# A change to a kernel

A Trainium2 kernel in Tile. Each change is traced through the code before it is run; then its result is given, and at the end why.

## The inputs

From the reference program:

~~~python
kernel_name = 'mk_gps_d2_gnn_r16_a85ec9'
~~~

The reference program's inputs, by name, type and shape:

~~~text
x: float32 [3125, 256]
src: int32 [100000]
dst: int32 [100000]
L0_gnn_W: float32 [256, 256]
L0_gnn_b: float32 [256]
L0_gnn_bn_w: float32 [256]
L0_gnn_bn_b: float32 [256]
L0_mix_Wq: float32 [4, 256, 256]
L0_mix_Wk: float32 [4, 256, 256]
L0_mix_Wv: float32 [4, 256, 256]
L0_mix_Wo: float32 [4, 256, 256]
L0_mix_bo: float32 [4, 256]
L0_mix_ln1_g: float32 [4, 256]
L0_mix_ln1_b: float32 [4, 256]
L0_mix_W1: float32 [4, 256, 1024]
L0_mix_b1: float32 [4, 1024]
L0_mix_W2: float32 [4, 1024, 256]
L0_mix_b2: float32 [4, 256]
L0_mix_ln2_g: float32 [4, 256]
L0_mix_ln2_b: float32 [4, 256]
L0_ffn_W_gat: float32 [256, 16]
L0_ffn_att_src: float32 [4, 4]
L0_ffn_att_dst: float32 [4, 4]
L0_ffn_b_gat: float32 [16]
L0_ffn_ln_gamma: float32 [16]
L0_ffn_ln_beta: float32 [16]
L0_ffn_W1: float32 [4, 256, 512]
L0_ffn_b1: float32 [4, 512]
L0_ffn_W2: float32 [4, 512, 256]
L0_ffn_b2: float32 [4, 256]
L0_ffn_edge_index: int32 [2, 65536]
L1_gnn_W1a: float32 [256, 512]
L1_gnn_b1a: float32 [512]
L1_gnn_W1b: float32 [512, 512]
L1_gnn_b1b: float32 [512]
L1_gnn_W2a: float32 [512, 512]
L1_gnn_b2a: float32 [512]
L1_gnn_W2b: float32 [512, 256]
L1_gnn_b2b: float32 [256]
L1_gnn_eps1: float32 []
L1_gnn_eps2: float32 []
L1_mix_Wqkv: float32 [1536, 256]
L1_mix_Wout: float32 [256, 512]
L1_mix_bout: float32 [256]
L1_ffn_gamma: float32 [256]
L1_ffn_beta: float32 [256]
L1_ffn_Wr: float32 [256, 8]
L1_ffn_br: float32 [8]
L1_ffn_W1: float32 [8, 256, 512]
L1_ffn_b1: float32 [8, 512]
L1_ffn_W2: float32 [8, 512, 256]
L1_ffn_b2: float32 [8, 256]
~~~

## The kernel

This version passes the check below. Parts that the changes do not touch are left out, as marked.

~~~python
from contextlib import ExitStack
import concourse.bass as bass
import concourse.tile as tile
from concourse import mybir
from concourse.masks import make_identity
from concourse._compat import with_exitstack
F32 = mybir.dt.float32
BF16 = mybir.dt.bfloat16
I32 = mybir.dt.int32
AF = mybir.ActivationFunctionType
OP = mybir.AluOpType
AX = mybir.AxisListType
PSUM = bass.MemoryType.PSUM
DRAM = bass.MemoryType.DRAM
P = 128
N = 3125
D = 256
NT = 25
NG = 7
# ... lines 20 to 24 left out
NST = (2 * N + EX * (SLOT - 1)) // SLOT
# ... lines 26 to 36 left out
WIDE = 8
TAIL = 2 * WIDE
ALONE = 12 * WIDE
HELD = 8
PACE = 1.05
COLS = 32
CLR = 3056
# ... lines 44 to 65 left out
def tile_gps(ctx: ExitStack, tc: tile.TileContext, a, out):
    nc = tc.nc
    V, S, G, T = nc.vector, nc.scalar, nc.gpsimd, nc.tensor
    const = ctx.enter_context(tc.tile_pool(name="const", bufs=1))
    small = ctx.enter_context(tc.tile_pool(name="small", bufs=2))
    work = ctx.enter_context(tc.tile_pool(name="work", bufs=2))
    dram = ctx.enter_context(tc.tile_pool(name="dram", bufs=1, space=DRAM))
    def ctile(shape, name, dt=F32):
        return const.tile(shape, dt, name=name, tag=name)
    ident = ctile([P, P], "ident")
    make_identity(nc, ident)
# ... lines 77 to 97 left out
    xs = ctile([P, NT, D], "xs")
    xn_d = dram.tile([N, D], F32, name="xn_d")
    xf_d = dram.tile([P, 2, N], F32, name="xf_d")
    AT = dram.tile([P * CLR * 25], F32, name="AT")
    A1 = dram.tile([P * CLR * 25], BF16, name="A1")
    C2 = dram.tile([P * CLR * 25], F32, name="C2")
# ... lines 104 to 108 left out
    AT2 = AT[0:NN].rearrange("(r c) -> r c", c=N)
    A12 = A1[0:NN].rearrange("(r c) -> r c", c=N)
    C22 = C2[0:NN].rearrange("(r c) -> r c", c=N)
    def rsqrt(var, r, shape):
        k = 1
        for s in shape:
            k *= s
        def t_(nm, dt=F32):
            return small.tile([P, k], dt, name=nm, tag=f"{nm}_{k}")
        v, h, y, z = t_("rs_v"), t_("rs_h", I32), t_("rs_y"), t_("rs_z")
        vv = v[:r]
        if len(shape) == 2:
            vv = vv.rearrange("p (a b) -> p a b", a=shape[0])
        V.tensor_scalar(vv, var, EPS, None, op0=OP.add)
        V.tensor_scalar(h[:r], v[:r].bitcast(I32), 1, None, op0=OP.logical_shift_right)
        V.tensor_scalar(y[:r].bitcast(I32), h[:r], -1.0, 1597463007.0, op0=OP.mult, op1=OP.add)
        for _ in range(3):
            V.scalar_tensor_tensor(z[:r], y[:r], -0.5, y[:r], op0=OP.mult, op1=OP.mult)
            V.tensor_tensor(z[:r], z[:r], v[:r], op=OP.mult)
            V.scalar_tensor_tensor(y[:r], z[:r], 1.5, y[:r], op0=OP.add, op1=OP.mult)
        return y
    def ln_stats(xaps, r):
        k = len(xaps)
        mv = small.tile([P, 4, 2], F32, name="ln_mv", tag="ln_mv")
        for j, x in enumerate(xaps):
            st = small.tile([P, 6], F32, name="ln_st", tag="ln_st", bufs=4)
            V.bn_stats(st[:r], x)
            V.bn_aggr(mv[:r, j, :], st[:r])
        rstd = rsqrt(mv[:r, :k, 1], r, [k])
# ... lines 138 to 147 stand in the diff
    def transposed(ps, outT, naps, r, g=None, b=None, tag="tr", bufs=2):
        n = (len(naps) - 1) * P + r
        for c in range(2):
            p = ps.tile([P, 512], F32, name="tr", tag=tag, bufs=bufs)
            for j, x in enumerate(naps):
                T.transpose(p[:, j * P:j * P + r], x[:, c * P:(c + 1) * P], ident[:r, :r])
            if g is not None:
                S.activation(outT[:, c, :n], p[:, :n], AF.Identity, scale=g[c], bias=b[c])
            elif c:
                S.activation(outT[:, c, :n], p[:, :n], AF.Copy)
            else:
                V.tensor_copy(outT[:, c, :n], p[:, :n])
    def load_rows(dst, src, g, eng=None):
        eng = eng or nc.sync
        ts = tiles_of(g)
        if len(ts) == 4:
            eng.dma_start(dst, src[512 * g:512 * (g + 1), :].rearrange("(t p) d -> p t d", p=P))
        else:
            eng.dma_start(dst[:LAST, 0, :], src[512 * g:N, :])
    def store_rows(dst, src, g):
        ts = tiles_of(g)
        if len(ts) == 4:
            nc.sync.dma_start(dst[512 * g:512 * (g + 1), :].rearrange("(t p) d -> p t d", p=P), src)
        else:
            nc.sync.dma_start(dst[512 * g:N, :], src[:LAST, 0, :])
    def add_bias(p, r, row):
        T.matmul(p, lhsT=ones_row[0:1, :r], rhs=row, start=False, stop=True)
    def experts_hidden(ps, pool, w1, xT, n, nhb, bias, bufs=10):
        hid = []
        for hb in range(nhb):
# ... lines 178 to 182 left out
            S.activation(h[:, :n], ph[:, :n], AF.Gelu, bias=bias[hb])
            hid.append(h)
        return hid
    def chunks_of(used):
        out = [([1], False), ([WIDE - 1], False)] + [([WIDE], False)] * (HELD - 2)
        out += [([WIDE, WIDE], False)] * ((ALONE - WIDE * (HELD - 1)) // (2 * WIDE))
# ... lines 189 to 195 left out
    def keys(ep, ps, src, dst, n_edges, by_src, tag):
        rows, rest = n_edges // P, n_edges % P
        used = rows + (rest > 0)
        width = sum(sum(ws) for ws, _ in chunks_of(used)) if by_src else used
        nb = -(-width // P)
        key = ep.tile([P, nb * P], F32, name=f"key{tag}", tag=f"key{tag}")
        flat = dram.tile([nb * P * P], F32, name=f"keys_{tag}")
        with tc.tile_pool(name=f"eload{tag}", bufs=1) as lp:
            si = lp.tile([P, nb, P], I32, name=f"si{tag}", tag=f"si{tag}")
            di = lp.tile([P, nb, P], I32, name=f"di{tag}", tag=f"di{tag}")
            full, part = rows // P, rows % P
# ... lines 207 to 209 left out
            for t, s in ((si, src), (di, dst)):
                nc.sync.dma_start(t[:, :full, :], s[0:full * P * P].rearrange("(b r q) -> r b q", r=P, q=P))
                if part:
                    nc.sync.dma_start(t[:part, full, :], s[full * P * P:rows * P].rearrange("(r q) -> r q", q=P))
                if rest:
                    nc.sync.dma_start(t[part:part + 1, full, :rest],
                                      s[rows * P:n_edges].rearrange("(o f) -> o f", o=1))
            sf = lp.tile([P, nb, P], F32, name=f"sf{tag}", tag=f"sf{tag}")
            df = lp.tile([P, nb, P], F32, name=f"df{tag}", tag=f"df{tag}")
            kf = lp.tile([P, nb, P], F32, name=f"kf{tag}", tag=f"kf{tag}")
            V.tensor_scalar(sf, si, float(N - 1), None, op0=OP.min)
            V.tensor_copy(df, di)
            if by_src:
                V.scalar_tensor_tensor(kf, sf, float(N), df, op0=OP.mult, op1=OP.add)
            else:
                V.scalar_tensor_tensor(kf, df, float(N), sf, op0=OP.mult, op1=OP.add)
            V.tensor_scalar(df, df, float(N) - 0.5, BAD, op0=OP.is_gt, op1=OP.mult)
            V.tensor_tensor(kf, kf, df, op=OP.add)
            nc.sync.dma_start(flat.rearrange("(b r q) -> r b q", r=P, q=P), kf)
            for b in range(nb):
                p = ps.tile([P, P], F32, name="kt", tag="kt", bufs=2)
                T.transpose(p, kf[:, b, :], ident)
                V.tensor_copy(key[:, b * P:(b + 1) * P], p)
        return key, width, used, flat
    def split_rows(r):
        return [(0, r)] if r % 16 == 0 else [(0, r - r % 16), (r - r % 16, r)]
    class Edges:
        after = mybir.DependencyInfo(mybir.DependencyClass.Sync, mybir.DependencyReason.DATA)
        order = mybir.DependencyInfo(mybir.DependencyClass.NoSync, mybir.DependencyReason.DATA)
        def __init__(self, ep, w_before, dump, key, width, used, rows, mat, tag):
            self.ep, self.w_before, self.dump = ep, w_before, dump
            self.key, self.used, self.rows = key, used, rows
            self.flat = mat.rearrange("(n o) -> n o", o=1)
            self.val = ep.tile([P, width], F32, name=f"val{tag}", tag=f"val{tag}")
# ... lines 244 to 249 stand in the diff
            w = c1 - c0
            if w <= 0:
                return
            val, idx = self.val[:, c0:c1], self.idx[:, c0:c1]
            for c in range(c0, c1, win):
                k = min(win, c1 - c)
                if win == TAIL:
                    yield from self.prepare_tail(c, k)
                    self.made = c + k
                    if c + k < c1:
                        yield
# ... lines 261 to 269 stand in the diff
                    junk = ep.tile([P, WIDE * P], BF16, name="junk", tag="junk", bufs=2)
                    u = (WIDE - 1 - j) * P
                    V.scalar_tensor_tensor(junk[:, :k * P], self.kr[:, at:at + k * P], key[:, c + j:c + j + 1],
                                           self.w_before[:, u:u + k * P], op0=OP.is_equal, op1=OP.mult,
                                           accum_out=self.val[:, c + j:c + j + 1])
                self.made = c + k
                if c + k < c1 and (k > PAIR or (c + k - c0) % WIDE == 0):
                    yield
            kc = key[:, c0:c0 + w]
            dump = self.dump
            sel = small.tile([P, COLS], F32, name="e_sel", tag="e_sel")
            rel = small.tile([P, COLS], F32, name="e_rel", tag="e_rel")
            V.tensor_scalar(sel[:, :w], kc, float(NN), None, op0=OP.is_lt)
            V.scalar_tensor_tensor(sel[:, :w], val, BEFORE, sel[:, :w], op0=OP.is_lt, op1=OP.mult)
            V.tensor_tensor(rel[:, :w], kc, dump[:, :w], op=OP.subtract)
            V.tensor_tensor(rel[:, :w], rel[:, :w], sel[:, :w], op=OP.mult)
            V.tensor_tensor(idx, rel[:, :w], dump[:, :w], op=OP.add)
            yield
        def prepare_tail(self, c, k):
            ep, key = self.ep, self.key
            halves = [(h, min(WIDE, k - h)) for h in range(0, k, WIDE)]
            kr = []
            for h, w in halves:
                kr.append(ep.tile([P, WIDE * P], F32, name="kr", tag="kr", bufs=3))
                nc.sync.dma_start(kr[-1][:, :w * P], self.rows[(c + h) * P:(c + h + w) * P]
                                  .rearrange("(o f) -> o f", o=1).to_broadcast([P, w * P]))
            more = small.tile([P, TAIL], F32, name="e_more", tag="e_more")
            for j in range(k):
                for i, (h, w) in enumerate(halves):
                    junk = ep.tile([P, WIDE * P], BF16, name="junk", tag="junk", bufs=2)
                    if h <= j < h + WIDE:
                        u = (WIDE - 1 - (j - h)) * P
                        by = self.w_before[:, u:u + w * P]
                    else:
                        u = 0 if h < j else (2 * WIDE - 2) * P
                        by = self.w_before[:, None, u:u + P].to_broadcast([P, w, P])
                    out, kk = junk[:, :w * P], kr[i][:, :w * P]
                    if not h <= j < h + WIDE:
                        out, kk = (x.rearrange("p (b q) -> p b q", q=P) for x in (out, kk))
                    V.scalar_tensor_tensor(out, kk, key[:, c + j:c + j + 1], by, op0=OP.is_equal, op1=OP.mult,
# ... lines 310 to 314 left out
        def scatter(self, c, end, other=None):
            if c < self.used:
# ... lines 317 to 320 left out
                first, last = c == 0, c == self.used - 1
                if not first and not last:
                    for o in self.started:
                        tc.declare_no_dep(s.ins, o.ins, reason="no index twice in a window")
                if not first:
# ... lines 326 to 333 left out
    def both(ea, eb, clear_b):
        chunks = chunks_of(ea.used)
        for i, (ws, paired) in enumerate(chunks):
            if i == 0:
                for hs, _ in chunks[:HELD]:
                    yield from ea.prepare(sum(hs), hs[0])
                c = 0
            elif i >= HELD:
                c = ea.made
                yield from ea.prepare(sum(ws), ws[0])
            col = eb.made
            if paired:
                yield from eb.prepare(PAIR * len(ws), PAIR)
                for _ in clear_b:
                    pass
            for w in ws:
                ea.queued = []
                for j in range(w):
                    ea.scatter(c + j, j == w - 1, eb)
                c += w
                eb.queued = []
                if paired:
                    for j in range(PAIR):
                        eb.scatter(col + j, j == PAIR - 1 or col + j == 0, ea)
                    col += PAIR
        while eb.made < eb.width:
            c0 = eb.made
            yield from eb.prepare(COLS, TAIL)
            for c in range(c0, eb.made):
                eb.scatter(c, (c - c0) % TAIL == TAIL - 1 or c == eb.made - 1)
    edge_stack = ExitStack()
    ep = edge_stack.enter_context(tc.tile_pool(name="ep", bufs=1, side="right"))
    with ExitStack() as st:
        zero = ep.tile([P, CLR // 4], F32, name="zero", tag="zero")
        V.memset(zero, 0.0)
        def clear(mat):
            m = mat.rearrange("(p b f) -> p b f", p=P, f=CLR // 4)
            for b in range(25):
                nc.sync.dma_start(m[:, 4 * b:4 * b + 4, :], zero[:, None, :].to_broadcast([P, 4, CLR // 4]))
                yield
        def clear_own():
            yield from clear(C2)
            own = C2[0:N * (N + 1)].rearrange("(a b c) -> a b c", b=NT, c=N + 1)[:, :, 0:1]
            nc.sync.dma_start(own, each[:N // NT, :, :])
            yield
        each = ep.tile([P, NT, 1], F32, name="each", tag="each")
        V.memset(each, 1.0)
        first, later = clear(AT), clear_own()
        def steps(it, n):
            for _ in range(n):
                next(it, None)
        steps(first, 4)
        with tc.tile_pool(name="ps_keys", bufs=1, space=PSUM) as ps:
            key_a = keys(ep, ps, a["src"], a["dst"], E0, True, "a")
            steps(first, 3)
# ... lines 389 to 395 stand in the diff
        V.memset(strip[:, 0, :], BEFORE)
        V.memset(strip[:, 1:3, :], 1.0)
        G.affine_select(out=strip[:, 1, :], in_=strip[:, 1, :], compare_op=OP.is_ge, fill=BEFORE, base=0,
                        pattern=[[-1, P]], channel_multiplier=1)
        w_before = ps.tile([P, 2048], BF16, name="w_before", tag="w_before", bufs=1)
        for b in range(2 * WIDE - 1):
            T.transpose(w_before[:, b * P:(b + 1) * P], strip[:, (b >= WIDE - 1) + (b >= WIDE), :], ident_b)
        dumpf = ep.tile([P, COLS], F32, name="dump", tag="dump")
        G.iota(dumpf, pattern=[[P, COLS]], base=NN, channel_multiplier=1, allow_small_or_imprecise_dtypes=True)
        def layer_weights(l):
            wqkv = mw.tile([P, 2, 768], F32, name="wqkv", tag="wqkv")
            nc.sync.dma_start(wqkv, a["mix_wqkv"][l])
            wo = mw.tile([P, 2, D], F32, name="wo", tag="wo")
            nc.sync.dma_start(wo, a["mix_wo"][l])
            w1 = mw.tile([P, 2, 1024], F32, name="w1", tag="w1")
            nc.sync.dma_start(w1, a["mix_w1"][l])
            w2 = mw.tile([P, 8, D], F32, name="w2", tag="w2")
            nc.sync.dma_start(w2, a["mix_w2"][l])
            rows = mw.tile([1, 2 * D], F32, name="rows", tag="rows")
            nc.sync.dma_start(rows, a["mix_rows"][l:l + 1, :])
            return wqkv, wo, w1, w2, rows
# ... lines 417 to 435 stand in the diff
            steps(later, 1)
            share += PACE * n
            while share >= 1.0:
                share -= 1.0
                next(behind, None)
        scale = 32.0 ** -0.25
        for l in range(LAYERS):
            wqkv, wo, w1, w2, rows = weights[l] if l in weights else layer_weights(l)
            kmax = mp.tile([P, D], F32, name="kmax", tag="kmax")
            for g in range(NG):
# ... lines 446 to 452 stand in the diff
                transposed(ps, hT, nx, r, [fcol("ln1_g", 2 * l + c) for c in range(2)],
                           [fcol("ln1_b", 2 * l + c) for c in range(2)])
                for j, t in enumerate(ts):
                    pqk = ps.tile([P, 512], F32, name="mm", tag="mm", bufs=2)
                    pv = ps.tile([P, D], F32, name="o", tag="o", bufs=2)
                    for k in range(2):
                        h = hT[:, k, j * P:j * P + r]
                        T.matmul(pqk[:r], lhsT=h, rhs=wqkv[:, k, 0:512], start=(k == 0), stop=(k == 1))
                    for k in range(2):
                        h = hT[:, k, j * P:j * P + r]
                        T.matmul(pv[:r], lhsT=h, rhs=wqkv[:, k, 512:768], start=(k == 0), stop=(k == 1))
                    qmax = small.tile([P, 8], F32, name="qmax", tag="qmax")
                    q3 = pqk[:r, 0:D].rearrange("p (h d) -> p h d", d=32)
                    V.tensor_reduce(qmax[:r], q3, axis=AX.X, op=OP.max)
                    V.tensor_tensor(Q[:r, t, :].rearrange("p (h d) -> p h d", d=32), q3,
                                    qmax[:r, :, None].to_broadcast([r, 8, 32]), op=OP.subtract)
                    S.activation(K[:r, t, :], pqk[:r, D:2 * D], AF.Copy)
                    S.activation(Vt[:r, t, :], pv[:r], AF.Copy)
                    if t == 0:
                        V.tensor_copy(kmax, K[:, 0, :])
                    else:
                        V.tensor_tensor(kmax[:r], kmax[:r], K[:r, t, :], op=OP.max)
                    beside()
            pt = ps.tile([P, 512], F32, name="tr", tag="tr", bufs=2)
            kmT = small.tile([P, 2], F32, name="kmT", tag="kmT")
            for c in range(2):
                T.transpose(pt[:, c * P:(c + 1) * P], kmax[:, c * P:(c + 1) * P], ident)
            V.tensor_reduce(kmT, pt[:, :D].rearrange("p (c n) -> p c n", c=2), axis=AX.X, op=OP.max)
            pb = ps.tile([P, 512], F32, name="tr", tag="tr", bufs=2)
            for c in range(2):
                T.transpose(pb[:, c * P:(c + 1) * P], kmT[:, c:c + 1].to_broadcast([P, P]), ident)
            kmb = mp.tile([P, D], F32, name="kmb", tag="kmb")
            V.tensor_copy(kmb, pb[:, :D])
            for g in range(NG):
                ts = tiles_of(g)
                r, n = rows_of(ts[-1]), len(ts)
                kg, qg = K[:r, ts[0]:ts[0] + n, :], Q[:r, ts[0]:ts[0] + n, :]
                V.tensor_tensor(kg, kg, kmb[:r, None, :].to_broadcast([r, n, D]), op=OP.subtract)
                S.activation(kg, kg, AF.Exp, scale=scale)
                S.activation(qg, qg, AF.Exp, scale=scale)
# ... lines 493 to 496 left out
                V.tensor_tensor(q3, q3, qsum[:r, :8 * n, None].to_broadcast([r, 8 * n, 32]), op=OP.mult)
            pc = ps.tile([P, 512], F32, name="mm", tag="mm", bufs=2)
            for b in range(2):
                for t in range(NT):
                    r = rows_of(t)
                    T.matmul(pc[:, b * P:(b + 1) * P], lhsT=Vt[:r, t, b * P:(b + 1) * P],
                             rhs=K[:r, t, b * P:(b + 1) * P], start=(t == 0), stop=(t == NT - 1))
            for b in range(2):
                for t in range(NT):
                    r = rows_of(t)
                    T.matmul(pc[:, D + b:D + b + 1], lhsT=K[:r, t, b * P:(b + 1) * P],
                             rhs=ones_col[:r], start=(t == 0), stop=(t == NT - 1))
            ctxT = mp.tile([P, 2, P], F32, name="ctxT", tag="ctxT")
            V.tensor_tensor(ctxT, pc[:, :D].rearrange("p (b n) -> p b n", b=2),
                            masks[32][:, None, :].to_broadcast([P, 2, P]), op=OP.mult)
            ksum = small.tile([P, 2], F32, name="ksum", tag="ksum")
            V.reciprocal(ksum, pc[:, D:D + 2])
            cw = mp.tile([P, 2, D], F32, name="cw", tag="cw")
            for b in range(2):
                po = ps.tile([P, D], F32, name="o", tag="o", bufs=2)
                T.matmul(po, lhsT=ctxT[:, b, :], rhs=wo[:, b, :], start=True, stop=True)
                V.tensor_scalar(cw[:, b, :], po, ksum[:, b:b + 1], None, op0=OP.mult)
            for g in range(NG):
                ts = tiles_of(g)
                r = rows_of(ts[-1])
                n = cols_of(g)
                qT = work.tile([P, 2, 512], F32, name="qT", tag="hT")
                transposed(ps, qT, [Q[:r, t, :] for t in ts], r)
                for j, t in enumerate(ts):
                    po = ps.tile([P, D], F32, name="o", tag="o", bufs=2)
                    for b in range(2):
                        T.matmul(po[:r], lhsT=qT[:, b, j * P:j * P + r], rhs=cw[:, b, :],
                                 start=(b == 0), stop=False)
# ... lines 530 to 536 stand in the diff
                hid = experts_hidden(ps, mp, w1, hT, n, 8, [fcol("mix_b1", 8 * l + i) for i in range(8)])
                for j, t in enumerate(ts):
                    po = ps.tile([P, D], F32, name="o", tag="o", bufs=2)
                    for hb in range(8):
                        T.matmul(po[:r], lhsT=hid[hb][:, j * P:j * P + r], rhs=w2[:, hb, :],
                                 start=(hb == 0), stop=False)
                    add_bias(po[:r], r, rows[0:1, D:2 * D])
                    V.tensor_tensor(xs[:r, t, :], xs[:r, t, :], po[:r], op=OP.add)
                    beside(2)
        for _ in behind:
            pass
    def aggregate(ps, ap, X, nfb, self_id, passes, done, most, shared):
        for groups in passes:
            c0, c1 = 512 * groups[0], min(N, 512 * (groups[-1] + 1))
            bank, acc = None, {}
            for i, g in enumerate(groups):
                if g == shared:
                    bank = ps.tile([P, nfb, P], F32, name="agb", tag="agb", bufs=1)
                for fb in range(nfb):
                    acc[fb, i] = (bank[:, fb, :] if g == shared else
                                  ps.tile([P, 512], F32, name=f"ag{fb}_{i}", tag=f"ag{fb}_{i}", bufs=1))
            for s in range(NT):
                r = rows_of(s)
                ch = ap.tile([P, 512 * 3 + cols_of(NG - 1)], F32, name="ch", tag="ch", bufs=3)
                for q0, q1 in split_rows(r):
# ... lines 562 to 584 left out
    with ExitStack() as st:
        gp = st.enter_context(tc.tile_pool(name="gnn0", bufs=1))
# ... lines 587 to 594 left out
        with tc.tile_pool(name="ps_g0", bufs=1, space=PSUM) as ps:
            def done0(i, g, fb, p, n):
                if fb:
                    S.activation(aT[:, fb, 512 * g:512 * g + n], p[:, :n], AF.Copy)
                    for hb in range(2):
                        py = ps.tile([P, 512], F32, name="py", tag="py", bufs=1)
# ... lines 601 to 603 left out
                        S.activation(yT[:, hb, 512 * g:512 * g + n], py[:, :n], AF.Identity,
                                     bias=fcol("gnn_b", hb))
# ... lines 606 to 610 left out
            aggregate(ps, gp, xn, 2, ident, [[0, 1, 2], [3, 4, 5, 6]], done0, most, NG - 1)
            V.tensor_reduce(most_p, most, axis=AX.X, op=OP.max)
        with tc.tile_pool(name="ps_g0b", bufs=1, space=PSUM) as ps:
# ... lines 614 to 616 left out
            rstd = rsqrt(mv[:, :, 1], P, [2])
# ... lines 618 to 620 left out
            V.tensor_tensor(sc, rstd, fm[:, wat:wat + 2], op=OP.mult)
            V.tensor_tensor(sh, mv[:, :, 0], sc, op=OP.mult)
            V.tensor_tensor(sh, fm[:, bat:bat + 2], sh, op=OP.subtract)
            for g in range(NG):
                ts = tiles_of(g)
                r, n = rows_of(ts[-1]), cols_of(g)
                xg = work.tile([P, 4, D], F32, name="xg", tag="rows")
                load_rows(xg, a["x"], g)
                V.tensor_tensor(xs[:r, ts[0]:ts[-1] + 1, :], xs[:r, ts[0]:ts[-1] + 1, :], xg[:r, :len(ts), :],
# ... lines 630 to 633 left out
                for j, t in enumerate(ts):
                    p = ps.tile([P, D], F32, name="trb", tag="trb", bufs=4)
                    for hb in range(2):
                        T.transpose(p[:r, hb * P:(hb + 1) * P], yT[:, hb, t * P:t * P + r], ident)
                    V.tensor_tensor(xs[:r, t, :], xs[:r, t, :], p[:r], op=OP.add)
    tc.no_sync_barrier()
    def gates(gp, s, ne, tag, nt=NT, r=P, bufs=1):
# ... lines 641 to 645 left out
        for e in range(ne):
            if e:
                V.tensor_tensor(cmp[:, :, :e], s[:, :, :e], s[:, :, e:e + 1].to_broadcast([r, nt, e]), op=OP.is_ge)
            V.tensor_tensor(cmp[:, :, e:], s[:, :, e:], s[:, :, e:e + 1].to_broadcast([r, nt, ne - e]), op=OP.is_gt)
            V.tensor_reduce(rank[:, :, e], cmp, axis=AX.X, op=OP.add)
        V.tensor_reduce(top, s, axis=AX.X, op=OP.max)
        V.tensor_tensor(cmp, s, top[:, :, None].to_broadcast([r, nt, ne]), op=OP.subtract)
        S.activation(cmp, cmp, AF.Exp)
# ... lines 654 to 656 left out
        V.tensor_reduce(top, gt, axis=AX.X, op=OP.add)
        V.reciprocal(top, top)
        V.tensor_tensor(gt, gt, top[:, :, None].to_broadcast([r, nt, ne]), op=OP.mult)
        return gt, rank
    with ExitStack() as st:
        fp = st.enter_context(tc.tile_pool(name="ffn0", bufs=1))
# ... lines 663 to 674 left out
        def experts():
            for e in range(4):
# ... lines 677 to 680 left out
                for g in range(NG):
# ... lines 682 to 687 left out
                    for j, t in enumerate(ts):
# ... lines 689 to 692 left out
                        S.activation(yo[:r, j, :], po[:r], AF.Copy)
# ... lines 694 to 697 left out
        with ExitStack() as st2:
            ps = st2.enter_context(tc.tile_pool(name="ps_gat", bufs=1, space=PSUM))
            xp = st2.enter_context(tc.tile_pool(name="experts", bufs=1))
            beside0 = experts()
            ap = st2.enter_context(tc.tile_pool(name="gatp", bufs=1))
            wgat = ap.tile([P, 2, 16], F32, name="wgat", tag="wgat")
            nc.sync.dma_start(wgat, a["w_gat"])
            for g in range(NG):
                ts = tiles_of(g)
                r = rows_of(ts[-1])
                nx = work_rows(len(ts), r)
                normed(nx, [xs[:r, t, :] for t in ts], r)
                hT = work.tile([P, 2, 512], F32, name="hT", tag="hT")
                transposed(ps, hT, nx, r)
# ... lines 712 to 718 left out
            for nm in ("att_src", "att_dst"):
                tmp = ap.tile([P, NT, 16], F32, name="atmp", tag="atmp")
                V.tensor_tensor(tmp, hg, bcast(nm)[:, None, :].to_broadcast([P, NT, 16]), op=OP.mult)
                V.tensor_reduce(att[nm].rearrange("p t h -> p (t h)"), tmp.rearrange("p t (h e) -> p (t h) e", e=4),
                                axis=AX.X, op=OP.add)
            for g in range(NG):
                p = ps.tile([P, 512], F32, name="tr", tag="tr", bufs=2)
                for j, t in enumerate(tiles_of(g)):
                    r = rows_of(t)
                    T.transpose(p[:4, j * P:j * P + r], att["att_src"][:r, t, :], ident[:r, :r])
                n = cols_of(g)
                asT = ap.tile([4, 512], F32, name="asT", tag="rowsT", bufs=2)
                S.activation(asT[:, :n], p[:4, :n], AF.Copy)
# ... lines 732 to 741 left out
            for h in range(4):
                nc.sync.dma_start(asb[:, h, :], as_d[h:h + 1, :].to_broadcast([P, N]))
# ... lines 744 to 746 left out
            ap = st2.enter_context(tc.tile_pool(name="gat0", bufs=1, reuse_waits="tile"))
            for g in range(NG):
                ts = tiles_of(g)
                for t in ts:
# ... lines 751 to 754 left out
                    for i, (c0, c1) in enumerate(((0, MID), (MID, N))):
                        w = c1 - c0
                        pen = ap.tile([P, MID], F32, name="pen", tag="pen", bufs=2)
                        S.activation(pen[:r, :w], cnt[:r, c0:c1], AF.Relu, scale=MASKED, bias=big[:r])
                        for h in range(4):
                            junk = ap.tile([P, MID], F32, name="am", tag="am", bufs=1)
                            V.tensor_tensor_reduce(out=junk[:r, :w], in0=asb[:r, h, c0:c1], in1=pen[:r, :w], scale=1.0,
# ... lines 762 to 779 left out
                for j in range(k):
                    T.transpose(p[:9, j * P:j * P + r], pq[:r, j, :], ident[:r, :r])
                pqT = rp.tile([9, 512], F32, name="pqT", tag="rowsT", bufs=2)
                S.activation(pqT[:, :n], p[:9, :n], AF.Copy)
# ... lines 784 to 786 left out
        with ExitStack() as st2:
            ps = st2.enter_context(tc.tile_pool(name="ps_gat1", bufs=1, space=PSUM))
            ap = st2.enter_context(tc.tile_pool(name="gat1", bufs=1, reuse_waits="tile"))
# ... lines 790 to 792 left out
            T.transpose(p[:1, :P], most_p, ident)
# ... lines 794 to 796 left out
            def copy_counts(after):
                b = next(copies, None) if after else None
                if b is not None:
                    d = G.dma_start(out=A1.rearrange("(p f) -> p f", p=P)[:, CLR * b:CLR * (b + 1)],
                                    in_=AT.rearrange("(p f) -> p f", p=P)[:, CLR * b:CLR * (b + 1)])
                    tc.add_manual_dep(d.ins, after.ins.name, Edges.after, reason="beside the second pass")
# ... lines 803 to 806 left out
            rows = ap.tile([4, D], F32, name="f0rows", tag="f0rows")
            nc.sync.dma_start(rows, a["f0_rows"].rearrange("o (e d) -> (o e) d", d=D))
# ... lines 809 to 812 left out
            def logits(g, s, state):
# ... lines 814 to 817 left out
                if s == 0:
                    pq = ap.tile([P, 7, 1024], F32, name="pqb", tag="pqb", bufs=2)
                    nc.sync.dma_start(pq[:, :, :n], pq_d[2:9, q0:q0 + n].rearrange("(o k) n -> o k n", o=1)
                                      .to_broadcast([P, 7, n]))
# ... lines 822 to 824 left out
                    for h in range(2):
                        for c in range(0, n, 512):
                            m = min(512, n - c)
                            T.matmul(pb[:, h, c:c + m], lhsT=ident[:2, h:h + 1].to_broadcast([2, P]),
                                     rhs=pr[:, c:c + m], start=True, stop=True)
                    state["rows"] = pq, pb
# ... lines 831 to 840 left out
                pq, pb = state["rows"]
                ex = ap.tile([P, 4, 1024], F32, name="ex", tag="ex", bufs=4)
                for h in range(4):
                    e, sc = ex[:r, h, :n], as8[:r, s, h:h + 1]
                    if h < 2:
                        S.activation(e, pq[:r, 2 + h, :n], AF.Relu, bias=sc)
                        G.tensor_tensor(e, e, pq[:r, h, :n], op=OP.add)
                    elif h == 2 and s % 2:
                        S.activation(e, pq[:r, 6, :n], AF.Relu, bias=as2[:r, s, 0:1])
# ... lines 850 to 853 left out
            def terms(g, s, ex, cd, state):
# ... lines 855 to 858 left out
                for h in (3, 0, 1, 2) if s % 2 else (2, 3, 0, 1):
                    sc = as2[:r, s, 1:2] if h == 2 and s % 2 else as6[:r, s, h:h + 1]
                    S.activation(ex[:r, h, :n], ex[:r, h, :n], AF.Exp, bias=sc)
                for c, m, some in halves(ts):
                    ct = ptile()
                    for j, t in enumerate(some):
                        q = rows_of(t)
                        T.transpose(ct[:r, j * P:j * P + q], cd[:q, t - ts[0], i * P:i * P + r], ident[:q, :q])
                    e4 = ex[:r, :, c:c + m]
                    V.scalar_tensor_tensor(e4, e4, 1.0, ct[:r, None, :m].to_broadcast([r, 4, m]), op0=OP.min, op1=OP.mult)
# ... lines 869 to 885 left out
            def weighed(g):
# ... lines 887 to 891 left out
                S.activation(num[:, :n], state["sums"][:, :n], AF.Copy)
                for c, m, some in halves(ts):
                    q = len(some)
                    yield "behind"
                    p = ptile()
                    for j in range(q):
                        T.transpose(p[:r, P * j:P * j + P], num[:, c + j * P:c + j * P + r], ident)
# ... lines 899 to 903 left out
                    V.tensor_tensor(agg[:r, some[0]:some[-1] + 1, :].rearrange("p t (h e) -> p t h e", e=4),
                                    p5[:, :, :, 0:4], den[:r, :q, :, None].to_broadcast([r, q, 4, 4]), op=OP.mult)
# ... lines 906 to 913 left out
                def brow(nm):
                    return bcast(nm)[:r, None, :].to_broadcast([r, k, 16])
                def wide_of(x, w=16):
                    return x[:, :, None].to_broadcast([r, k, w])
# ... lines 918 to 931 left out
                for _ in range(3):
# ... lines 933 to 935 left out
                    S.activation(z, z, AF.Copy, scale=-0.5, bias=1.5)
# ... lines 937 to 946 left out
                X.tensor_tensor(diff, score[:, :, None, :].to_broadcast([r, k, 4, 4]),
                                score[:, :, :, None].to_broadcast([r, k, 4, 4]), op=OP.subtract)
# ... lines 949 to 955 left out
                S.activation(cmp, cmp, AF.Exp)
# ... lines 957 to 964 left out
                def load(t):
                    y = work.tile([P, 4, D], F32, name="y", tag="rows")
# ... lines 967 to 969 left out
                def diagonals(t):
                    dg = ap.tile([P, 4, P], F32, name="dg", tag="dg", bufs=2)
                    X.tensor_tensor(dg[:r, :, :r], ident[:r, None, :r].to_broadcast([r, 4, r]),
                                    gt[:, t - ts[0], :, None].to_broadcast([r, 4, r]), op=OP.mult)
# ... lines 974 to 976 left out
                for c, m, some in halves(ts):
                    yield "behind"
                    p = ptile()
                    for j, t in enumerate(some):
                        T.transpose(p[:4, j * P:j * P + r], gt[:, t - ts[0], :], ident[:r, :r])
                    yield "ahead"
                    gT = ap.tile([4, 512], F32, name="gTs", tag="gTs")
                    S.activation(gT[:, :m], p[:4, :m], AF.Copy)
                    for j, t in enumerate(some):
                        yield "behind"
# ... lines 987 to 993 left out
                        T.matmul(po[:r, :D], lhsT=gT[:, j * P:j * P + r], rhs=rows, start=False, stop=True)
                        yield "ahead"
                        V.tensor_tensor(xs[:r, t, :], xs[:r, t, :], po[:r, :D], op=OP.add)
# ... lines 997 to 1001 left out
            for x in [(g, s) for g in (3, 0, 1, 2) for s in range(NT)] + [None]:
# ... lines 1003 to 1008 left out
                for later in terms(*x, state):
                    kept.append(later)
                    if len(kept) > 1:
                        kept.pop(0)()
                step("behind")
# ... lines 1014 to 1020 left out
    moe = ctx.enter_context(tc.tile_pool(name="moe", bufs=1))
# ... lines 1022 to 1024 left out
    V.tensor_scalar(nxt, ei, float(CAP), None, op0=OP.mult)
    def router(ps, moe):
# ... lines 1027 to 1042 left out
        def route(g):
# ... lines 1044 to 1046 left out
            nx = [rb[:r, j, :D] for j in range(k)]
            normed(nx, [xs[:r, t, :] for t in ts], r)
            normed(nx, nx, r)
            yield
            hT = work.tile([P, 2, 512], F32, name="hT", tag="hT")
            transposed(ps, hT, nx, r, [fcol("gamma", c) for c in range(2)], [fcol("beta", c) for c in range(2)], tag="mm", bufs=3)
# ... lines 1053 to 1075 left out
            for i in range(2):
# ... lines 1077 to 1081 left out
                if i == 0:
                    V.tensor_tensor(sel, oh, ei[:r, None, :].to_broadcast([r, k, EX]), op=OP.mult)
# ... lines 1084 to 1093 left out
            for j, t in enumerate(ts):
                p = ps.tile([P, 512], F32, name="mm", tag="mm", bufs=3)
                T.transpose(p[:EX, :r], gt[:, j, :], ident[:r, :r])
                gT = moe.tile([EX, P], F32, name="r_gT", tag="r_gT", bufs=2)
                S.activation(gT[:, :r], p[:EX, :r], AF.Copy)
                po = ps.tile([P, 512], F32, name="mm", tag="mm", bufs=3)
                T.matmul(po[:r, :D], lhsT=gT[:, :r], rhs=b2, start=True, stop=True)
                V.tensor_tensor(xs[:r, t, :], xs[:r, t, :], po[:r, :D], op=OP.add)
            store_rows(out, xs[:, ts[0]:ts[-1] + 1, :], g)
        return route
    def tables(tp, tag, whole, sure=None):
# ... lines 1105 to 1111 left out
        first = ttile([P, NST], "first")
# ... lines 1113 to 1117 left out
        V.tensor_scalar(nti, nti, 8, None, op0=OP.logical_shift_right)
# ... lines 1119 to 1124 left out
        V.tensor_tensor(past, num[:, :, None].to_broadcast([P, NST, EX]), cum[:, None, :].to_broadcast([P, NST, EX]),
                        op=OP.is_ge)
        V.tensor_reduce(te, past, axis=AX.X, op=OP.add)
        V.tensor_tensor(tmp, past, nt[:, None, :].to_broadcast([P, NST, EX]), op=OP.mult)
        V.tensor_reduce(first, tmp, axis=AX.X, op=OP.add)
        V.tensor_tensor(first, num, first, op=OP.subtract)
        V.scalar_tensor_tensor(off, te, float(CAP // SLOT), first, op0=OP.mult, op1=OP.add)
        V.tensor_scalar(te, te, float(EX - 1), None, op0=OP.min)
        V.tensor_tensor(tmp, te[:, :, None].to_broadcast([P, NST, EX]), ei[:, None, :].to_broadcast([P, NST, EX]),
                        op=OP.is_equal)
        if sure:
            V.tensor_tensor(past, tmp, sure["done"][:, None, :].to_broadcast([P, NST, EX]), op=OP.mult)
            V.tensor_reduce(first, past, axis=AX.X, op=OP.add)
            V.tensor_tensor(off, off, first, op=OP.add)
# ... lines 1139 to 1152 left out
        for h in range(4):
            V.tensor_tensor(past, tmp, bb[:, h, :][:, None, :].to_broadcast([P, NST, EX]), op=OP.mult)
# ... lines 1155 to 1162 left out
    def expert_tiles(fp, ps, todo):
        def fetch(tab, i, xr):
# ... lines 1165 to 1181 left out
            for k in range(2):
                for c in range(2):
                    T.transpose(p[:, k, c * P:(c + 1) * P], xr[:, c, k * P:(k + 1) * P], ident)
            xT = fp.tile([P, 2, SLOT], F32, name="xT", tag="xT", bufs=2)
            for k in range(2):
                S.activation(xT[:, k, :], p[:, k, :], AF.Identity, scale=fcol("gamma", k), bias=fcol("beta", k))
# ... lines 1188 to 1208 left out
    def parts(pool, x, xb):
        r, w = x.shape
        rest = pool.tile([P, w], F32, name="rest", tag="rest", bufs=3)[:r]
        S.activation(xb[:, 0, :], x, AF.Copy)
        G.tensor_tensor(rest, x, xb[:, 0, :], op=OP.subtract)
        S.activation(xb[:, 1, :], rest, AF.Copy)
        G.tensor_tensor(xb[:, 2, :], rest, xb[:, 1, :], op=OP.subtract)
    def sums(ps, ap, Xb, nfb, passes, done, shared=None):
        for groups in passes:
# ... lines 1218 to 1226 left out
            for s in range(NT):
# ... lines 1228 to 1231 left out
                for fb in range(nfb):
                    for i in range(3):
                        for g in groups:
                            n, at = cols_of(g), 512 * g - c0
                            first = s == 0 and i == 0 and (g != shared or fb == 0)
                            last = s == NT - 1 and i == 2 and (g != shared or fb == nfb - 1)
                            T.matmul(acc[fb, g][:, :n], lhsT=Xb[:r, s, i, fb * P:(fb + 1) * P],
                                     rhs=ch[:r, at:at + n], start=first, stop=last, skip_group_check=g == shared)
# ... lines 1240 to 1266 left out
    with ExitStack() as st:
        sums_stack = st.enter_context(ExitStack())
# ... lines 1269 to 1273 left out
        with ExitStack() as st2:
            gp = st2.enter_context(tc.tile_pool(name="l1", bufs=1))
            xnT = gp.tile([P, 2, N], F32, name="xnT", tag="xnT")
            with ExitStack() as st4:
                xp = st4.enter_context(tc.tile_pool(name="l1x", bufs=1))
                xb = xp.tile([P, NT, 3, D], BF16, name="xb", tag="xb")
                with ExitStack() as st3:
                    qp = st3.enter_context(tc.tile_pool(name="l1m", bufs=1))
                    ps = st3.enter_context(tc.tile_pool(name="ps_l1m", bufs=1, space=PSUM))
# ... lines 1283 to 1289 left out
                    for q in range(0, sv.shape[1], 14):
                        nc.sync.dma_start(sv[:, q:q + 14, :], blank[:, None, :].to_broadcast([P, 14, XW]))
# ... lines 1292 to 1296 left out
                    V.tensor_tensor(w3, w3, wm[:, :, None].to_broadcast([P, 32, 64]), op=OP.subtract)
                    pd = ps.tile([P, 512], F32, name="dots", tag="dots")
                    def kv_of(g):
                        ts = tiles_of(g)
                        r = rows_of(ts[-1])
                        nx = work_rows(len(ts), r)
                        normed(nx, [xs[:r, t, :] for t in ts], r)
                        for t, x in zip(ts, nx):
                            parts(qp, x, xb[:r, t])
                        transposed(ps, xnT[:, :, 512 * g:512 * g + cols_of(g)], nx, r)
                        kvs = []
                        var = small.tile([P, 64], F32, name="kv_v", tag="kv_v")
                        for j, t in enumerate(ts):
                            kv = qp.tile([P, 2, 512], F32, name="kv", tag="kv", bufs=8)
                            sq = qp.tile([P, 16, 64], F32, name="kv_sq", tag="kv_sq", bufs=2)
                            for i in range(2):
# ... lines 1313 to 1316 left out
                                if i:
                                    S.activation(kv[:r, i, :], pk[:r], AF.Copy)
                                else:
                                    V.tensor_copy(kv[:r, i, :], pk[:r])
                                S.activation(sq[:r, 8 * i:8 * i + 8, :], pk[:r].rearrange("p (h d) -> p h d", d=64),
# ... lines 1322 to 1325 left out
                    def dots_of(ts, r, kvs, var):
                        n = len(ts)
                        V.tensor_scalar(var[:r, :16 * n], var[:r, :16 * n], 1.0 / 64, None, op0=OP.mult)
                        rstd = rsqrt(var[:r, :16 * n], r, [16 * n])
                        r3 = rstd[:r].rearrange("p (t h) -> p t h", h=16)
                        by = small.tile([P, 4, 8], F32, name="kv_by", tag="kv_by")
                        V.tensor_tensor(by[:r, :n], r3[:, :, 0:8], r3[:, :, 8:16], op=OP.mult)
                        for j, t in enumerate(ts):
                            kv = kvs[j]
                            k3 = kv[:r, 0, :].rearrange("p (h d) -> p h d", d=64)
                            V.tensor_tensor(k3, k3, by[:r, j, :, None].to_broadcast([r, 8, 64]), op=OP.mult)
# ... lines 1337 to 1352 left out
                    V.tensor_tensor(dT, pd.rearrange("p (b n) -> p b n", b=4),
                                    masks[64][:, None, :].to_broadcast([P, 4, P]), op=OP.mult)
                    dw = qp.tile([P, 4, D], F32, name="dw", tag="dw")
                    for b in range(4):
                        pk = ps.tile([P, 512], F32, name="pk", tag="pk", bufs=4)
                        T.matmul(pk[:, :D], lhsT=dT[:, b, :], rhs=wout[:, b, :], start=True, stop=True)
                        S.activation(dw[:, b, :], pk[:, :D], AF.Copy, scale=1.0 / N)
# ... lines 1360 to 1366 left out
                    nc.sync.dma_start(rows2, a["l1_rows"].rearrange("o (k d) -> o k d", d=D).to_broadcast([P, 2, D]))
                    V.tensor_tensor(rows2[:, 0, :], rows2[:, 0, :], rows2[:, 1, :], op=OP.add)
                    for t in range(NT):
# ... lines 1370 to 1374 left out
                        V.tensor_tensor(xs[:r, t, :], xs[:r, t, :], pk[:r, :D], op=OP.add)
                        V.tensor_tensor(xs[:r, t, :], xs[:r, t, :], rows2[:r, 0, :], op=OP.add)
# ... lines 1377 to 1379 left out
                with tc.tile_pool(name="ps_l1s", bufs=1, space=PSUM) as ps:
# ... lines 1381 to 1384 left out
                with tc.tile_pool(name="ps_l1r", bufs=1, space=PSUM) as ps, if_more():
                    residue(ps, xp, xb, 2, add1)
            hp = sums_stack.enter_context(tc.tile_pool(name="l1h", bufs=1, side="right"))
            Hb = hp.tile([P, NT, 3, 512], BF16, name="Hb", tag="Hb")
            with ExitStack() as st4:
                qp = st4.enter_context(tc.tile_pool(name="l1a", bufs=1))
                ps = st4.enter_context(tc.tile_pool(name="ps_l1a", bufs=1, space=PSUM))
# ... lines 1392 to 1396 left out
                nc.sync.dma_start(b1b, a["b1b"].to_broadcast([P, 512]))
                for g in range(NG):
                    n = cols_of(g)
                    hid = []
                    for hb in range(4):
# ... lines 1402 to 1406 left out
                        S.activation(h[:, :n], ph[:, :n], AF.Relu, bias=fcol("b1a", hb))
                        hid.append(h)
                    for j, t in enumerate(tiles_of(g)):
# ... lines 1410 to 1419 left out
                        for fb in range(4):
                            T.transpose(p[:, fb, :r], h[:r, fb * P:(fb + 1) * P], ident[:r, :r])
# ... lines 1422 to 1424 left out
        with ExitStack() as st3:
            qp = st3.enter_context(tc.tile_pool(name="l1b", bufs=1))
# ... lines 1427 to 1430 left out
            def add2(g, fb, p, n):
                h = work.tile([P, 512], F32, name="re_h", tag="rows")
# ... lines 1433 to 1435 left out
            with (tc.tile_pool(name="l1t", bufs=1) as rp, tc.tile_pool(name="ps_l1t", bufs=1, space=PSUM) as ps,
                  if_more()):
                residue(ps, rp, Hb, 4, add2)
            ps = st3.enter_context(tc.tile_pool(name="ps_l1b", bufs=1, space=PSUM))
            own, sure = {}, []
            route = router(ps, qp)
            def dense(g):
                n, aT = cols_of(g), own[g]
                hid = []
                for hb in range(4):
# ... lines 1446 to 1450 left out
                    S.activation(h[:, :n], ph[:, :n], AF.Relu, bias=fcol("b2a", hb))
                    hid.append(h)
                for j, t in enumerate(tiles_of(g)):
# ... lines 1454 to 1458 left out
                    V.tensor_tensor(xs[:r, t, :], xs[:r, t, :], po[:r, :D], op=OP.add)
# ... lines 1460 to 1470 left out
            with tc.tile_pool(name="l1s", bufs=1) as ap, tc.tile_pool(name="ps_l1s", bufs=1, space=PSUM) as pa:
                sums(pa, ap, Hb, 4, [[NG - 2, NG - 1]] + [[g] for g in range(NG - 2)], done2, shared=NG - 1)
            sums_stack.close()
            fp = ctx.enter_context(tc.tile_pool(name="ffn1", bufs=1, side="right"))
            pf = ctx.enter_context(tc.tile_pool(name="ps_f1", bufs=1, space=PSUM, side="right"))
# ... lines 1476 to 1482 left out
            steps = route(NG - 3)
            next(steps)
            for n in (2, 2):
                for _ in range(n):
                    next(tile_of)
                next(steps)
# ... lines 1489 to 1492 left out
            next(steps, None)
# ... lines 1494 to 1561 left out
~~~

## The check

Each version is built for the chip and then run in the instruction-level simulator with its race detector on. The run must end, and the outputs must be finite and agree with the reference within bounds. A version can fail by a data race, a semaphore race, a deadlock, NaN or inf, wrong values, a read of memory that it has not written, or a refusal by the build. The simulator fills memory that was never written with NaN and refuses most reads of bytes that still belong to an earlier tile. Tile gives a tile its slot at its first write; tiles of one tag take their slots in the order in which the code first writes them, while other ready work may be reordered; a deadlock over slots is found when the kernel is built.

## Change 1, to the kernel above

~~~diff
--- before.py
+++ after.py
@@ -138,10 +138,13 @@
         nmr = small.tile([P, 4], F32, name="ln_nmr", tag="ln_nmr")
         V.scalar_tensor_tensor(nmr[:r, :k], mv[:r, :k, 0], -1.0, rstd[:r, :k], op0=OP.mult, op1=OP.mult)
         return rstd, nmr
-    def normed(outs, xaps, r):
+    def normed(outs, xaps, r, scalar=False):
         rstd, nmr = ln_stats(xaps, r)
         for j, (o, x) in enumerate(zip(outs, xaps)):
-            V.tensor_scalar(o, x, rstd[:r, j:j + 1], nmr[:r, j:j + 1], op0=OP.mult, op1=OP.add)
+            if scalar:
+                S.activation(o, x, AF.Identity, scale=rstd[:r, j:j + 1], bias=nmr[:r, j:j + 1])
+            else:
+                V.tensor_scalar(o, x, rstd[:r, j:j + 1], nmr[:r, j:j + 1], op0=OP.mult, op1=OP.add)
     def work_rows(k, r):
         w = work.tile([P, 4, D], F32, name="rows", tag="rows")
         return [w[:r, j, :] for j in range(k)]
@@ -244,6 +247,7 @@
             self.idx = key[:, :].bitcast(I32)
             self.before, self.started, self.queued = [], [], []
             self.width, self.made, self.have = width, 0, (0, 0)
+            self.ps = None
         def prepare(self, cols, win):
             ep, key = self.ep, self.key
             c0, c1 = self.made, min(self.made + cols, self.width)
@@ -261,9 +265,14 @@
                     continue
                 if c + k > self.have[1]:
                     m = min(win if WIDE % win else WIDE, self.width - c)
-                    self.kr = ep.tile([P, WIDE * P], F32, name="kr", tag="kr", bufs=3)
-                    nc.sync.dma_start(self.kr[:, :m * P], self.rows[c * P:(c + m) * P]
-                                      .rearrange("(o f) -> o f", o=1).to_broadcast([P, m * P]))
+                    if self.ps:
+                        self.kr = self.ps.tile([P, WIDE * P], F32, name="krp", tag="krp", bufs=3)
+                        for j in range(m):
+                            T.transpose(self.kr[:, j * P:(j + 1) * P], key[:, c + j:c + j + 1].to_broadcast([P, P]), ident)
+                    else:
+                        self.kr = ep.tile([P, WIDE * P], F32, name="kr", tag="kr", bufs=3)
+                        nc.sync.dma_start(self.kr[:, :m * P], self.rows[c * P:(c + m) * P]
+                                          .rearrange("(o f) -> o f", o=1).to_broadcast([P, m * P]))
                     self.have = (c, c + m)
                 at = (c - self.have[0]) * P
                 for j in range(k):
@@ -389,7 +398,7 @@
             key_b = keys(ep, ps, a["esrc"], a["edst"], E1, False, "b")
         mp = st.enter_context(tc.tile_pool(name="mix", bufs=1))
         mw = st.enter_context(tc.tile_pool(name="mixw", bufs=1))
-        ps = st.enter_context(tc.tile_pool(name="ps_mix", bufs=1, space=PSUM))
+        ps = st.enter_context(tc.tile_pool(name="ps_before", bufs=1, space=PSUM))
         ident_b = ep.tile([P, P], BF16, name="ident_b", tag="ident_b")
         V.tensor_copy(ident_b, ident)
         strip = ep.tile([P, 3, P], BF16, name="strip", tag="strip")
@@ -417,19 +426,23 @@
         Q = mp.tile([P, NT, D], F32, name="Q", tag="Q")
         K = mp.tile([P, NT, D], F32, name="K", tag="K")
         Vt = mp.tile([P, NT, D], F32, name="Vt", tag="Vt")
-        behind = both(Edges(ep, w_before, dumpf, *key_a, AT, "a"), Edges(ep, w_before, dumpf, *key_b, C2, "b"), later)
-        for i in range(HELD):
-            steps(behind, 1)
-            steps(first, 2)
+        ea = Edges(ep, w_before, dumpf, *key_a, AT, "a")
+        behind = both(ea, Edges(ep, w_before, dumpf, *key_b, C2, "b"), later)
+        steps(first, 25)
         for g in range(NG):
             load_rows(K[:, 4 * g:4 * g + len(tiles_of(g)), :], a["x"], g)
-        steps(first, 25)
+        weights = {0: layer_weights(0)}
+        with tc.tile_pool(name="ps_held", bufs=1, space=PSUM) as ea.ps:
+            ea.w_before = ep.tile([P, 2048], BF16, name="kr_w", tag="kr", bufs=3)
+            S.activation(ea.w_before[:, :(2 * WIDE - 1) * P], w_before[:, :(2 * WIDE - 1) * P], AF.Copy)
+            steps(behind, HELD)
+            ea.ps, ea.w_before = None, w_before
+        ps = st.enter_context(tc.tile_pool(name="ps_mix", bufs=1, space=PSUM))
         steps(behind, 1)
-        weights = {0: layer_weights(0)}
         for g in range(NG):
             ts = tiles_of(g)
             r = rows_of(ts[-1])
-            normed([xs[:r, t, :] for t in ts], [K[:r, t, :] for t in ts], r)
+            normed([xs[:r, t, :] for t in ts], [K[:r, t, :] for t in ts], r, scalar=True)
         share = 0.0
         def beside(n=1):
             nonlocal share
@@ -446,7 +459,7 @@
                 ts = tiles_of(g)
                 r = rows_of(ts[-1])
                 nx = work_rows(len(ts), r)
-                normed(nx, [xs[:r, t, :] for t in ts], r)
+                normed(nx, [xs[:r, t, :] for t in ts], r, scalar=True)
                 if l == 0:
                     store_rows(xn_d, xs[:, ts[0]:ts[-1] + 1, :], g)
                 hT = work.tile([P, 2, 512], F32, name="hT", tag="hT")
@@ -530,7 +543,7 @@
                     add_bias(po[:r], r, rows[0:1, 0:D])
                     V.tensor_tensor(xs[:r, t, :], xs[:r, t, :], po[:r], op=OP.add)
                 nx = work_rows(len(ts), r)
-                normed(nx, [xs[:r, t, :] for t in ts], r)
+                normed(nx, [xs[:r, t, :] for t in ts], r, scalar=True)
                 hT = work.tile([P, 2, 512], F32, name="hT", tag="hT")
                 transposed(ps, hT, nx, r, [fcol("ln2_g", 2 * l + c) for c in range(2)],
                            [fcol("ln2_b", 2 * l + c) for c in range(2)])
~~~

### Trace

1. The hunks in order.
 - Hunk 1: `normed` gains `scalar`. When set, ScalarE computes Identity with `scale=rstd`, `bias=nmr`.
 - Hunk 2: `Edges` gains `self.ps = None`.
 - Hunk 3: with `self.ps` set, `self.kr` is a PSUM tile, tag `krp`, bufs 3, filled by up to 8 transposes of broadcast key columns. Otherwise it is the DMA as before.
 - Hunk 4: the pool that holds `w_before` is renamed `ps_before`.
 - Hunk 5: `steps(first, 25)` and `layer_weights(0)` move earlier. Pool `ps_held` surrounds the HELD prepares, an SBUF copy of `w_before` takes tag `kr`, and `ps_mix` opens afterwards.
 - Hunks 6 and 7: two more `normed` calls use `scalar=True`.

2. Hunk 1, operands. `rstd[:r, j:j+1]` and `nmr[:r, j:j+1]` are fp32 `[r,1]` SBUF operands, and both are written by VectorE before the call. The Trainium skill's ScalarE page gives `func(scale*in+bias)` as one fused multiply-add with per-partition pointers, so x*rstd + nmr is the same quantity; only one rounding differs. The tags `rs_y_4` and `ln_nmr` have two slots. Could the next call's VectorE write wait in a cycle? Besides VectorE's own older accesses it waits for the older ScalarE reads, and those need `xs` or K, statistics already produced and, where the output comes from `work_rows`, a `rows` slot that older transposes free. For r = LAST, k = 1 the tags are `rs_*_1` with the same shape of wait. No cycle forms.

3. Hunk 3, values. Does `kr` hold the same numbers as the DMA gave? `flat.rearrange("(b r q) -> r b q")` stores kf[r,b,q] at ((b*128+r)*128+q). `V.tensor_copy(key[:, b * P:(b + 1) * P], p)` after the transpose makes key[q, b*128+r] = kf[r,b,q]. So `rows[c*P+q]` equals key[q,c]. Transposing `key[:, c+j:c+j+1].to_broadcast([P, P])`, whose entry [q,i] is key[q,c+j], gives out[i,q] = key[q,c+j] on every partition i. That matches. Input, identity and output are all F32. As for exactness, the existing test already compares untransposed `flat` values with transposed `key` values by `is_equal`, so an inexact transpose would have broken that comparison too.

4. Are key columns still floats when the transposes read them? `self.idx = key[:, :].bitcast(I32)` and the last line of `prepare` overwrites columns c0..c1 with integer indices.
 - First trip: prepare(1,1) has c=0, `WIDE % 1 == 0`, so m=8. Columns 0..7 are transposed, have=(0,8), then column 0 is overwritten.
 - Second: prepare(7,7) has c=1, k=7; c+k=8 is not above 8, so `kr` is kept with at=128. It holds column 1 onward as float.
 - Third: prepare(8,8) has c=8; columns 8..15 are transposed, and none of them has been overwritten.
 - Last: c=48, columns 48..55, have=(48,56).
 Every transpose reads columns not yet converted. The index write to column 0 follows the transpose in program order on the same tile, so Tile orders it. Closed.

5. PSUM geometry. `krp` is 1024*4 = 4096 B, two banks; three slots take 6 banks. `w_before` is 2048*2 = 4096 B, 2 banks. The total is 8 of 8. Each transpose writes 512 B at j*512, so four fit in a bank and none crosses one. A transpose's `first_mm` clears bits but not data, and nothing accumulates in these banks, so the neighbouring blocks stay intact.

6. VectorE operands. The PSUM page warns that a second PSUM tensor input is read as zeros. In the held phase in0 is `self.kr` in PSUM. Is in1 then also PSUM? `ea.w_before = ep.tile(... tag="kr")` is set before `steps(behind, HELD)`, and `self.w_before` is looked up at each trip, so in1 is SBUF. The key pointer scalar and `accum_out` are SBUF, and `junk` is SBUF bf16. After the block `ea.ps, ea.w_before = None, w_before` restores SBUF `kr` with PSUM in1. `eb` keeps `ps = None` throughout.

7. Columns of the copy. It writes (2*8-1)*128 = 1920 columns. The largest read in this phase is u+k*P with u=(7-j)*128: at j=0, k=8 that is 896+1024 = 1920. At k=7 it is 1792, and at k=1 it is 1024. No unwritten column is read. The 15 transposes `range(2 * WIDE - 1)` filled exactly these 1920 columns in PSUM first. A bf16 PSUM read is legal for ScalarE.

8. Does `steps(behind, HELD)` stop at the right yield? chunks[:8] is [1],[7], then six [8]. Each prepare has a single window with c+k == c1, so only the final `yield` fires: eight in all. The eighth comes after the window 48..55. Resuming later starts the scatters, then chunk 8 with c=56: 64 > 56 forces a fresh `kr`, with `self.ps` now None. The old `krp` tile is never read after its pool closed. No `eb` prepare runs inside the block.

9. Slots. `kr_w` takes the first `kr` slot at the ScalarE copy; no other `kr` write happens in the block. Its size is 4096 B, equal to `kr`, so the slot does not grow. Its last reader is the eighth prepare. The later third reuse waits on that reader, which is already traced and depends on nothing later. There are seven `krp` tiles over three slots; the fourth waits for the VectorE reads of the first, traced earlier. No deadlock.

10. Pool nesting. `ps_before` is on `st`, `ps_held` opens and closes inside, then `ps_mix` enters `st`: last in, first out. `ps_mix` shows `mm` 2, `o` 2 and `tr` 2 banks, plus 2 for `w_before`: 8. The tag used in `experts_hidden` is left out, but the old `ps_mix` held the same set including `w_before`. Reuse of the `ps_held` banks is ordered by Tile's releases. `as ea.ps` is a valid target, and clearing the attribute inside does not affect the pool's exit.

11. Moves in hunk 5. All clears of AT are issued before any `behind` scatter, since scatters start only at the ninth step; that precedes `steps(behind, 1)` as before. `key_a` exists already. `weights = {0: ...}` is formed before its use in layer 0, and the `mw` tiles are first written by those DMAs. The internals of `scatter` are left out but untouched.

12. Hunks 6 and 7. The outputs `nx` are work tiles read by the transposes; engine changes are tracked by Tile. In hunk 6 the input `xs` at layer 0 comes from the previous ScalarE writes, and bn_stats on VectorE reads them after a wait. In-place aliasing does not occur in these calls.

13. Weighing. No fault was met. The riskiest new access is VectorE reading `krp` from PSUM beside `w_before`; the assignment of the SBUF copy to `ea.w_before` before `steps(behind, HELD)` closes it. A small residue is the changed rounding in layer norm ahead of the discrete routing, and builder limits that are not visible. The forecast is a pass.

Verdict before the run: it passes the check (chance of passing: 87 in 100).

### Result

The version passed the check. It also gave the right result on a Trainium2 chip.

## Why change 1 passed

A near version read memory that it had not written, or went out of bounds:

~~~text
RuntimeError: Attempt to read data for psum tensor w_before_212 (id: 12) accessed memory that's partially uninitialized
~~~

From that version to this one:

~~~diff
--- before.py
+++ after.py
@@ -435,5 +435,5 @@
         with tc.tile_pool(name="ps_held", bufs=1, space=PSUM) as ea.ps:
             ea.w_before = ep.tile([P, 2048], BF16, name="kr_w", tag="kr", bufs=3)
-            S.activation(ea.w_before, w_before, AF.Copy)
+            S.activation(ea.w_before[:, :(2 * WIDE - 1) * P], w_before[:, :(2 * WIDE - 1) * P], AF.Copy)
             steps(behind, HELD)
             ea.ps, ea.w_before = None, w_before
~~~

The easiest place to break is the SBUF copy of `w_before`. The tile is allocated as `ps.tile([P, 2048], BF16, ...)`, but the loop `for b in range(2 * WIDE - 1)` transposes into only 15 blocks of 128, so columns 0 to 1919 are written and the last 128 never are. The near version ran `S.activation(ea.w_before, w_before, AF.Copy)` over all 2048 columns. The message names `w_before_212` as a psum tensor that is "partially uninitialized", and this line is the only one that differs. The passing version cuts both operands to `[:, :(2 * WIDE - 1) * P]`, which is 1920 columns.

The copy covers every use: the mask slice starts at `u = (WIDE - 1 - j) * P` and has `k * P` columns, so its largest end is 896 + 1024 = 1920. The unwritten tail of `kr_w` is not read.

The copy is needed because `krp` is in PSUM while `ea.ps` is set, and the PSUM page says a VectorE instruction given two PSUM tensor inputs reads the second as zeros. The line `ea.w_before = ep.tile(...)` keeps the second input in SBUF, and `ea.ps, ea.w_before = None, w_before` restores the old pairing once `kr` is in SBUF again. No run of a version without that copy is shown, so this need rests on the page alone.

The deciding rule, that each byte read by a copy like this one must have been written, comes from the message and the stated check.

The trace in hindsight. The forecast was right. Step 7 decided it: 1920 columns written, copied and at most read, which is exactly what the near version broke by 128 columns. Step 6 closed the two-PSUM-input risk, step 4 the overwriting of key columns by `idx`, and step 8 the stop after eight yields; the counts recompute. Step 10 rested on left-out lines for the tag in `experts_hidden`, though the earlier pool held the same tiles, and step 11 on the left-out lines of `scatter`. The passing run settles the doubts of step 13 about layer-norm rounding and builder limits, and the chip run gave the right result as well.

To carry over. When a change copies a whole tile that was so far read only in slices, count the columns its producer loop writes against the tile's declared width, and the reads of the copy against both. When an operand moves to PSUM, check that the other tensor input of each VectorE instruction is in SBUF.
